# A change to a kernel

A Trainium2 kernel in Tile. Each change is traced through the code before it is run; then its result is given, and at the end why.

## The inputs

From the reference program:

~~~python
kernel_name = 'mk_perceiver_d2_seqx_r4_3cf217'
~~~

The reference program's inputs, by name, type and shape:

~~~text
x: float32 [128, 32, 256]
ctx_1024: float32 [128, 257, 256]
mask_BxSxS2_ik1: int32 [128, 32, 257]
L0_xattn_Wq: float32 [256, 256]
L0_xattn_bq: float32 [256]
L0_xattn_Wk: float32 [256, 256]
L0_xattn_bk: float32 [256]
L0_xattn_Wv: float32 [256, 256]
L0_xattn_bv: float32 [256]
L0_xattn_Wo: float32 [256, 256]
L0_xattn_bo: float32 [256]
L0_attn_W_in: float32 [512, 256]
L0_attn_conv_w: float32 [256, 3]
L0_attn_W_x: float32 [96, 256]
L0_attn_W_dt: float32 [256, 64]
L0_attn_b_dt: float32 [256]
L0_attn_A_log: float32 [256, 16]
L0_attn_D_param: float32 [256]
L0_attn_W_C: float32 [256, 16]
L0_attn_W_out: float32 [256, 256]
L0_ffn_w1: float32 [1024, 256]
L0_ffn_b1: float32 [1024]
L0_ffn_w2: float32 [256, 1024]
L0_ffn_b2: float32 [256]
L1_xattn_Wq: float32 [256, 256]
L1_xattn_Wk: float32 [256, 256]
L1_xattn_Wv: float32 [256, 256]
L1_xattn_Wo: float32 [256, 256]
L1_attn_w_qkv: float32 [256, 768]
L1_attn_w_proj: float32 [256, 256]
L1_attn_b_proj: float32 [256]
L1_ffn_switch_w: float32 [256, 8]
L1_ffn_switch_b: float32 [8]
L1_ffn_w1: float32 [8, 256, 1024]
L1_ffn_b1: float32 [8, 1024]
L1_ffn_w2: float32 [8, 1024, 256]
L1_ffn_b2: float32 [8, 256]
~~~

## The kernel

This version passes the check below. Parts that the changes do not touch are left out, as marked.

~~~python
from contextlib import ExitStack
from itertools import chain
import concourse.bass as bass
import concourse.tile as tile
from concourse import mybir
from concourse._compat import with_exitstack
F32 = mybir.dt.float32
F16 = mybir.dt.float16
F8 = mybir.dt.float8e4
I32 = mybir.dt.int32
U8 = mybir.dt.uint8
AF = mybir.ActivationFunctionType
ALU = mybir.AluOpType
AX = mybir.AxisListType
PSUM = bass.MemoryType.PSUM
B, S, D = 128, 32, 256
S2 = 257
H, DK = 16, 16
P = 128
NT = B * S
NTILE = NT // P
GB = 4
GT = GB * S
NG = B // GB
GTILE = GT // P
NSC = 512 // GT
NST, RANK = 16, 64
HID = 1024
NE, FF = 8, 1024
NEG = -1.0e9
BT = 256
NDYN = NT // BT - 1
NBLK = NE + NDYN
X_PROB, X_TOK, XROW = 2 * D, 2 * D + 1, 2 * D + 2
BIG = float(1 << 23)
CHUNKS = ((0, 86), (86, 86), (172, 86))
S2P = 258
V_BQ, V_BK, V_BV, V_BDT, V_D = 0, 2, 4, 6, 8
V_CONV, V_ALOG, V_FB1, V_MB1 = 10, 16, 48, 56
V_N = V_MB1 + NE * 8
R_BO, R_B2, R_BP, R_SB = 0, 256, 512, 768
R_N = 776
C_ID, C_M8, C_M4, C_PHI, C_RANK, C_SEL = 0, 128, 136, 140, 172, 180
C_N = C_SEL + NST * P
@with_exitstack
def perceiver_kernel(ctx: ExitStack, tc: tile.TileContext, a: dict, out: bass.AP):
    nc = tc.nc
    keep = ctx.enter_context(tc.tile_pool(name="keep", bufs=1))
    ps = ctx.enter_context(tc.tile_pool(name="ps", bufs=4, space=PSUM))
    cst = keep.tile([P, C_N], F32, tag="cst", name="cst")
    nc.sync.dma_start(cst, a["consts"])
    vec = keep.tile([P, V_N], F32, tag="vec", name="vec")
    nc.sync.dma_start(vec, a["vecs"])
    row = keep.tile([P, R_N], F32, tag="row", name="row")
# ... lines 55 to 58 left out
    mhalf = keep.tile([P, GTILE], F32, tag="mhalf", name="mhalf")
    nc.gpsimd.memset(mhalf, -0.5)
    def iota(name, shape, pattern, base=0, mul=0):
        n = keep.tile([P, *shape], I32, tag=name + "_i", name=name + "_i")
        nc.gpsimd.iota(n, pattern=pattern, base=base, channel_multiplier=mul)
        f = keep.tile([P, *shape], F32, tag=name, name=name)
        nc.gpsimd.tensor_copy(f, n)
        return f
    before = iota("before", [P], [[1, P]], 0, -1)
    nc.vector.tensor_single_scalar(before, before, 0.0, ALU.is_gt)
    ones = keep.tile([P, P], F32, tag="ones", name="ones")
# ... lines 70 to 75 left out
    carry = keep.tile([P, NE], F32, tag="carry", name="carry")
    nc.vector.tensor_copy(carry, ebase)
    dram = ctx.enter_context(tc.tile_pool(name="dram", bufs=1, space=bass.MemoryType.DRAM))
    xs = dram.tile([NE * NT, XROW], F32, tag="xs", name="xs")
    xs_rows = xs.rearrange("(e g p) x -> g p e x", e=NE, p=P)
    zero = keep.tile([P, XROW], F32, tag="zero", name="zero")
    nc.gpsimd.memset(zero, 0.0)
    def psum():
        return ps.tile([P, 512], F32, tag="ps", name="ps")
    def weave(*layers):
        layers = list(layers)
        while layers:
            for layer in list(layers):
                if next(layer, weave) is weave:
                    layers.remove(layer)
    def layernorm_t(pool, t0, n, dst):
        st = pool.tile([P, n, nc.vector.BN_STATS_DIM], F32, tag="ln_st", name="ln_st")
        mv = pool.tile([P, n, nc.vector.BN_AGGR_DIM], F32, tag="ln_mv", name="ln_mv")
        for i in range(n):
            nc.vector.bn_stats(st[:, i, :], x_of[t0 + i])
            nc.vector.bn_aggr(mv[:, i, :], st[:, i, :])
        ve = pool.tile([P, n], F32, tag="ln_ve", name="ln_ve")
        nc.gpsimd.tensor_scalar_add(ve, mv[:, :, 1], 1e-5)
        rs = pool.tile([P, n], F32, tag="ln_rs", name="ln_rs")
        nc.gpsimd.tensor_tensor(rs, ve, mhalf[:, :n], ALU.pow)
        for i in range(n):
            xn = pool.tile([P, D], F32, tag="ln_xn", name="ln_xn")
            nc.vector.tensor_scalar(
                xn, x_of[t0 + i], mv[:, i, 0:1], rs[:, i : i + 1], ALU.subtract, ALU.mult
            )
            yield
            pt = psum()
            for c in range(2):
                nc.tensor.transpose(pt[:, c * P : (c + 1) * P], xn[:, c * P : (c + 1) * P], ident)
            nc.scalar.copy(
                dst[:, :, i * P : (i + 1) * P], pt[:, : 2 * P].rearrange("p (c t) -> p c t", c=2)
            )
    groups = ExitStack()
    wp = groups.enter_context(tc.tile_pool(name="wp", bufs=1))
    def weight(name, k, n):
        w = wp.tile([P, k // P, n], F32, tag=name, name=name)
        nc.sync.dma_start(w, a[name].rearrange("(c p) n -> p c n", p=P))
        return w
    wq0, wk0, wv0, wo0 = (weight(f"L0_xattn_W{i}", D, D) for i in "qkvo")
    w_in = weight("L0_attn_W_in", D, 2 * D)
    w_x = weight("L0_attn_W_x", D, RANK + 2 * NST)
    w_dtc = wp.tile([RANK + NST, D], F32, tag="w_dtc", name="w_dtc")
# ... lines 123 to 125 left out
    w_out = weight("L0_attn_W_out", D, D)
    w1 = weight("L0_ffn_w1", D, HID)
    wq1, wk1, wv1, wo1 = (weight(f"L1_xattn_W{i}", D, D) for i in "qkvo")
    w_qkv = weight("L1_attn_w_qkv", D, 3 * D)
    w_proj = weight("L1_attn_w_proj", D, D)
    w2q = wp.tile([P, HID // P, D], F8, tag="w2q", name="w2q")
    with tc.tile_pool(name="w2raw", bufs=1) as raw:
        w2 = raw.tile([P, HID // P, D], F32, tag="w2", name="w2")
        nc.sync.dma_start(w2, a["L0_ffn_w2"].rearrange("(c p) n -> p c n", p=P))
        nc.scalar.activation(w2q, w2, AF.Copy, saturate=False)
    b2q = wp.tile([P, D], F16, tag="b2q", name="b2q")
    nc.vector.tensor_copy(b2q, row[:, R_B2 : R_B2 + D])
    sw = weight("L1_ffn_switch_w", D, NE)
    neg_a = wp.tile([P, 2 * NST], F32, tag="neg_a", name="neg_a")
    nc.scalar.activation(neg_a, vec[:, V_ALOG : V_ALOG + 2 * NST], AF.Exp)
    nc.vector.tensor_scalar_mul(neg_a, neg_a, -1.0)
    negs = wp.tile([P, 1], F32, tag="negs", name="negs")
    nc.gpsimd.memset(negs, NEG)
    fpar = wp.tile([P, 2], F32, tag="fpar", name="fpar")
    nc.vector.tensor_reduce(fpar, mask8.rearrange("p (a r) -> p r a", r=2), AX.X, ALU.add)
    fpar4 = wp.tile([P, 2], F32, tag="fpar4", name="fpar4")
    nc.vector.tensor_scalar_mul(fpar4, fpar, 0.25)
    tpar = wp.tile([P, 2], F32, tag="tpar", name="tpar")
# ... lines 149 to 151 left out
    pairs = wp.tile([P, 2, DK], F32, tag="pairs", name="pairs")
    nc.vector.tensor_copy(pairs, tpar.unsqueeze(2).to_broadcast([P, 2, DK]))
    bq4 = wp.tile([P, 2, 2], F32, tag="bq4", name="bq4")
# ... lines 155 to 160 left out
    phi = wp.tile([P, P], F32, tag="phi", name="phi")
# ... lines 162 to 165 left out
    with tc.tile_pool(name="bvraw", bufs=1) as raw:
        bvb = raw.tile([P, 2, P], F32, tag="bvb", name="bvb")
# ... lines 168 to 174 left out
    NA = 3
    decay = [wp.tile([P, NSC, GB, S], F32, tag=f"decay{i}", name=f"decay{i}") for i in range(NA)]
    for t in decay:
        nc.gpsimd.memset(t, 0.0)
    cx = groups.enter_context(tc.tile_pool(name="cx", bufs=9))
    xp = groups.enter_context(tc.tile_pool(name="xp", bufs=6))
    gp = groups.enter_context(tc.tile_pool(name="gp", bufs=1))
    bp = groups.enter_context(tc.tile_pool(name="bp", bufs=2))
    sc = groups.enter_context(tc.tile_pool(name="sc", bufs=2, space=PSUM))
    def keys_values(ctxt, wk, wv, bk):
        kt = bp.tile([P, 2, S2P], F32, tag="kt", name="kt")
        for m in range(2):
            pk = psum()
            for c in range(2):
                nc.tensor.matmul(
                    pk[:, :S2P],
                    wk[:, c, m * P : (m + 1) * P],
                    ctxt[:, c, :],
                    start=(c == 0),
                    stop=(c == 1),
                )
            if bk is None:
                nc.vector.tensor_copy(kt[:, m, :], pk[:, :S2P])
            else:
                nc.vector.tensor_scalar_add(kt[:, m, :], pk[:, :S2P], vec[:, bk + m : bk + m + 1])
        v = bp.tile([86, 3, D], F32, tag="v", name="v")
        pv = psum()
        for n, (k0, kn) in enumerate(CHUNKS):
            if n == 2:
                pv = psum()
            o = pv[:kn, (n % 2) * D : (n % 2 + 1) * D]
            for c in range(2):
                nc.tensor.matmul(
                    o,
                    ctxt[:, c, k0 : k0 + kn],
                    wv[:, c, :],
                    start=(c == 0),
                    stop=(c == 1),
                )
            if n == 1:
                nc.scalar.copy(v[:, 0:2, :], pv[:86, :].rearrange("p (n d) -> p n d", n=2))
            elif n == 2:
                nc.scalar.copy(v[:kn, 2, :], o)
        return kt, v
    def project(ot, t, w, bias_row=None):
        pp = psum()
        for c in range(2):
            nc.tensor.matmul(pp[:, :D], ot[:, c, :], w[:, c, :], start=(c == 0), stop=(c == 1))
        if bias_row is None:
            nc.vector.tensor_add(x_of[t], x_of[t], pp[:, :D])
        else:
            y = bp.tile([P, D], F32, tag="y", name="y")
            nc.vector.tensor_add(y, pp[:, :D], row[:, bias_row : bias_row + D])
            nc.gpsimd.tensor_add(x_of[t], x_of[t], y)
    def project_t(w, col, xt):
        pq = psum()[:, : 2 * GT]
        for m in range(2):
            for c in range(2):
                nc.tensor.matmul(
                    pq[:, m * GT : (m + 1) * GT],
                    w[:, c, col + m * P : col + (m + 1) * P],
                    xt[:, c, :],
                    start=(c == 0),
                    stop=(c == 1),
                )
        return pq
    def by_parity(pq, scale, bias=None):
        z = gp.tile([P, 2, GB, 2, S], F32, tag="qz", name="qz", bufs=3)
        for r in range(2):
            if bias is None:
                src = pq.rearrange("p (m b q) -> p m b q", m=2, b=GB)
                if r:
                    nc.vector.tensor_scalar_mul(z[:, :, :, r, :], src, scale[:, r : r + 1])
                else:
                    nc.scalar.activation(
                        z[:, :, :, r, :], src, AF.Copy, scale=scale[:, r : r + 1]
                    )
                continue
            for m in range(2):
                nc.scalar.activation(
                    z[:, m, :, r, :],
                    pq[:, m * GT : (m + 1) * GT].rearrange("p (b q) -> p b q", b=GB),
                    AF.Identity,
                    scale=scale[:, r : r + 1],
                    bias=bias[:, m, r : r + 1],
                )
        return z
    def pair(z, i, m, b):
        return z[32 * i : 32 * i + 32, m, b].rearrange("p r q -> p (r q)")
    def heads_out(po, pts, vs):
        for m in range(2):
            for n, (pt, v) in enumerate(zip(pts, vs)):
                for i in range(4):
                    nc.tensor.matmul(
                        po[32 * i : 32 * i + 32, m * 64 : (m + 1) * 64],
                        v[:, m * P + 32 * i : m * P + 32 * i + 32],
                        pt[:, i, m * 64 : (m + 1) * 64],
                        start=(n == 0),
                        stop=(n == len(vs) - 1),
                    )
    def own_heads(dst, po):
        src = [po[..., r, :] for r in range(2)]
        nc.vector.tensor_scalar_mul(dst, src[0], fpar[:, 0:1])
        nc.vector.scalar_tensor_tensor(dst, src[1], fpar[:, 1:2], dst, ALU.mult, ALU.add)
    def cross_attention_0(g, ctxts, masks):
        xt = gp.tile([P, 2, GT], F32, tag="xt", name="xt", bufs=3)
        yield from layernorm_t(bp, g * GTILE, GTILE, xt)
        qz = by_parity(project_t(wq0, 0, xt), fpar4, bq4)
        for t in range(GTILE):
            masked = bp.tile([P, 4, S2], U8, tag="masked", name="masked")
            nc.gpsimd.tensor_single_scalar(masked, masks[t], 0, ALU.is_gt)
            ot = bp.tile([P, 2, P], F32, tag="ot", name="ot")
            for j in range(4):
                kt, v = keys_values(ctxts[4 * t + j], wk0, wv0, V_BK)
                yield
                p = bp.tile([P, 4, S2], F32, tag="p", name="p")
                nmax = bp.tile([P, 4], F32, tag="nmax", name="nmax")
                sums = bp.tile([P, 4], F32, tag="sums", name="sums")
                for hf in range(2):
                    s = sc.tile([P, 2, 512], F32, tag="sc", name="sc")
# ... lines 295 to 318 left out
                            bias=nmax[:, i : i + 1],
                            accum_out=sums[:, i : i + 1],
                        )
                yield
                rinv = bp.tile([P, 4], F32, tag="rinv", name="rinv")
                nc.vector.reciprocal(rinv, sums)
                rmat = bp.tile([P, 4, 2 * DK], F32, tag="rmat", name="rmat")
                nc.gpsimd.tensor_tensor(
                    rmat,
                    pairs.rearrange("p r d -> p (r d)").unsqueeze(1).to_broadcast([P, 4, 2 * DK]),
# ... lines 329 to 331 left out
                pt = bp.tile([86, 3, 4, P], F32, tag="pt", name="pt")
                for n, (k0, kn) in enumerate(CHUNKS):
# ... lines 334 to 340 left out
                    if n == 1:
                        nc.vector.tensor_copy(dst, pp[:kn, :])
                    else:
                        nc.scalar.copy(dst, pp[:kn, :])
                yield
                po = psum()
                kns = [min(kn, S2 - k0) for k0, kn in CHUNKS]
                heads_out(
                    po,
                    [pt[:kn, n] for n, kn in enumerate(kns)],
                    [v[:kn, n, :] for n, kn in enumerate(kns)],
# ... lines 352 to 360 left out
                ri = bp.tile([P, P], F32, tag="ri", name="ri")
                nc.scalar.copy(ri, po[:, P : 2 * P])
                nc.vector.tensor_mul(ri, ri, po[:, :P])
                rv = ri.rearrange("p (m r q) -> p m r q", m=2, r=2)
                nc.gpsimd.tensor_add(
                    ot[:, :, 32 * j : 32 * j + 32], rv[:, :, 0, :], rv[:, :, 1, :]
                )
            yield
            project(ot, g * GTILE + t, wo0, bias_row=R_BO)
    def state_space(g):
        xt = gp.tile([P, 2, GT], F32, tag="xt", name="xt", bufs=3)
        yield from layernorm_t(bp, g * GTILE, GTILE, xt)
        def tmp(tag, shape=(P, 2, GT)):
            return gp.tile(list(shape), F32, tag=tag, name=tag)
        zs = tmp("zs", (P, GTILE, D))
        for i in range(GTILE):
            pz = psum()
# ... lines 378 to 382 left out
                    start=(c == 0),
                    stop=(c == 1),
                )
            nc.scalar.activation(zs[:, i, :], pz[:, :D], AF.Sigmoid)
            nc.vector.tensor_mul(zs[:, i, :], zs[:, i, :], pz[:, :D])
        yield
        xc = tmp("xc_y")
        nc.vector.tensor_copy(xc, project_t(w_in, 0, xt).rearrange("p (m t) -> p m t", m=2))
        cv = tmp("cv_l")
        for m in range(2):
            w = vec[:, V_CONV + 3 * m : V_CONV + 3 * m + 3]
            nc.vector.tensor_scalar_mul(cv[:, m, :], xc[:, m, :], w[:, 1:2])
            src = xc[:, m, :].rearrange("p (b t) -> p b t", t=S)
            dst = cv[:, m, :].rearrange("p (b t) -> p b t", t=S)
            nc.vector.scalar_tensor_tensor(
                dst[:, :, 1:], src[:, :, : S - 1], w[:, 0:1], dst[:, :, 1:], ALU.mult, ALU.add
            )
            nc.vector.scalar_tensor_tensor(
                dst[:, :, : S - 1], src[:, :, 1:], w[:, 2:3], dst[:, :, : S - 1], ALU.mult, ALU.add
            )
        xs = tmp("xs")
        nc.scalar.activation(xs, cv, AF.Sigmoid)
        nc.vector.tensor_mul(xs, xs, cv)
        yield
        pd = psum()
        for c in range(2):
            nc.tensor.matmul(
                pd[: RANK + NST, :GT],
                w_x[:, c, : RANK + NST],
# ... lines 412 to 425 left out
            )
        cp = tmp("cp", (RANK + NST, GT))[RANK:]
        nc.vector.tensor_copy(cp, pc[RANK : RANK + NST, :GT])
        yield
        pv = psum()
        for m in range(2):
            nc.tensor.matmul(
                pv[:, m * GT : (m + 1) * GT],
                w_dt[:, m * P : (m + 1) * P],
                db[:RANK, :],
                start=True,
                stop=True,
            )
        yield
        e = tmp("e")
        dt = tmp("dt")
        for m in range(2):
            bias = vec[:, V_BDT + m : V_BDT + m + 1]
            nc.scalar.activation(e[:, m, :], pv[:, m * GT : (m + 1) * GT], AF.Abs, bias=bias)
            nc.vector.tensor_scalar(
                dt[:, m, :], pv[:, m * GT : (m + 1) * GT], bias, 0.0, ALU.add, ALU.max
            )
        nc.scalar.activation(e, e, AF.Exp, scale=-1.0)
# ... lines 449 to 453 left out
        nc.vector.tensor_sub(l, l, u)
        nc.vector.scalar_tensor_tensor(dt, dt, 1e-5, l, ALU.add, ALU.add)
        nc.vector.tensor_mul(u, dt, xs)
        acc = [tmp(f"acc{m}", (P, NSC, GT)) for m in range(2)]
        for n in range(0, NST, NSC):
            yield
            pb = psum()
            for r in range(NSC):
                nc.tensor.matmul(
                    pb[:, r * GT : (r + 1) * GT],
                    cst[RANK : RANK + NST, C_SEL + (n + r) * P : C_SEL + (n + r + 1) * P],
# ... lines 465 to 468 left out
            for m in range(2):
# ... lines 470 to 478 left out
                bx = gp.tile([P, NSC, GT], F32, tag="bx", name="bx", bufs=2)
# ... lines 480 to 484 left out
                st = acc[m] if n == 0 else gp.tile([P, NSC, GT], F32, tag="st", name="st", bufs=2)
                nc.vector.tensor_tensor_scan(
# ... lines 487 to 490 left out
                    ALU.mult,
                    ALU.add,
                )
                if n:
                    nc.gpsimd.tensor_add(acc[m], acc[m], st)
        yield
        pcm = psum()
        for m in range(2):
            nc.tensor.matmul(
                pcm[:, m * GT : (m + 1) * GT],
                w_c[:, m * P : (m + 1) * P],
# ... lines 502 to 506 left out
        for m in range(2):
# ... lines 508 to 511 left out
            nc.vector.scalar_tensor_tensor(
                yt[:, m, :], xs[:, m, :], vec[:, V_D + m : V_D + m + 1], yt[:, m, :],
                ALU.mult, ALU.add,
            )
        for i in range(GTILE):
            yield
            po = psum()
            for c in range(2):
                nc.tensor.matmul(
                    po[:, :D],
                    yt[:, c, i * P : (i + 1) * P],
                    w_out[:, c, :],
# ... lines 524 to 526 left out
            y = bp.tile([P, D], F32, tag="y", name="y")
            nc.vector.tensor_mul(y, zs[:, i, :], po[:, :D])
            t = g * GTILE + i
            nc.gpsimd.tensor_add(x_of[t], x_of[t], y)
    def quantised_ffn(g):
        xt = gp.tile([P, 2, GT], F32, tag="xt", name="xt", bufs=3)
        yield from layernorm_t(bp, g * GTILE, GTILE, xt)
        hq = gp.tile([P, HID // P, GT], F8, tag="hq", name="hq")
        for f in range(0, HID // P, NSC):
            yield
            ph = psum()
            for r in range(NSC):
                for c in range(2):
                    nc.tensor.matmul(
                        ph[:, r * GT : (r + 1) * GT],
                        w1[:, c, (f + r) * P : (f + r + 1) * P],
                        xt[:, c, :],
                        start=(c == 0),
                        stop=(c == 1),
                    )
            for r in range(NSC):
                nc.scalar.activation(
                    hq[:, f + r, :],
                    ph[:, r * GT : (r + 1) * GT],
                    AF.Relu,
                    bias=vec[:, V_FB1 + f + r : V_FB1 + f + r + 1],
                    saturate=False,
                )
        for i in range(GTILE):
            yield
            po = psum()
            for f in range(HID // P):
                nc.tensor.matmul(
                    po[:, :D],
                    hq[:, f, i * P : (i + 1) * P],
                    w2q[:, f, :],
                    start=(f == 0),
                    stop=(f == HID // P - 1),
                )
            y16 = bp.tile([P, D], F16, tag="y16", name="y16")
            nc.vector.tensor_add(y16, po[:, :D], b2q)
            t = g * GTILE + i
            nc.vector.tensor_add(x_of[t], x_of[t], y16)
    def cross_attention_1(g, ctxts):
        xt = gp.tile([P, 2, GT], F32, tag="xt", name="xt", bufs=3)
        yield from layernorm_t(bp, g * GTILE, GTILE, xt)
        qz = by_parity(project_t(wq1, 0, xt), fpar4)
        for t in range(GTILE):
            ot = bp.tile([P, 2, P], F32, tag="ot", name="ot")
            for j in range(4):
                kt, v = keys_values(ctxts[4 * t + j], wk1, wv1, None)
                yield
                pt = bp.tile([86, 3, 4, P], F32, tag="pt", name="pt")
                for hf in range(2):
                    s = sc.tile([P, 2, 512], F32, tag="sc", name="sc")
                    for n, (k0, kn) in enumerate(CHUNKS):
                        for m in range(2):
                            for r in range(2):
                                i = 2 * hf + r
                                nc.tensor.matmul(
                                    s[:kn, r, n * P + m * 64 : n * P + (m + 1) * 64],
                                    kt[32 * i : 32 * i + 32, m, k0 : k0 + kn],
                                    pair(qz, i, m, 4 * t + j),
                                    start=True,
                                    stop=True,
                                )
                    nc.scalar.activation(
                        pt[:, :, 2 * hf : 2 * hf + 2, :].rearrange("p n r q -> p r n q"),
                        s[:86, :, : 3 * P].rearrange("p r (n q) -> p r n q", n=3),
                        AF.Sigmoid,
                    )
                yield
                po = psum()
                heads_out(po, [pt[:, n] for n in range(3)], [v[:, n, :] for n in range(3)])
                own_heads(
                    ot[:, :, 32 * j : 32 * j + 32],
                    po[:, :P].rearrange("p (m r q) -> p m r q", m=2, r=2),
                )
            yield
            project(ot, g * GTILE + t, wo1)
    def self_attention(g):
        xt = gp.tile([P, 2, GT], F32, tag="xt", name="xt", bufs=3)
        yield from layernorm_t(bp, g * GTILE, GTILE, xt)
        qt = gp.tile([P, 2, GT], F32, tag="qt", name="qt", bufs=2)
        nc.scalar.copy(
# ... lines 612 to 614 left out
        for i in range(GTILE):
# ... lines 616 to 623 left out
                )
            v = bp.tile([P, D], F32, tag="vs", name="vs")
            nc.scalar.copy(v, pv[:, :D])
            yield
            p = bp.tile([P, H, S], F32, tag="ps_", name="ps_", bufs=1)
            for hf in range(2):
                s = sc.tile([P, 2, 512], F32, tag="sc", name="sc")
# ... lines 631 to 643 left out
                nc.vector.scalar_tensor_tensor(
# ... lines 645 to 647 left out
                    phi.unsqueeze(1).to_broadcast([P, 2, P]),
                    ALU.mult,
                    ALU.add,
                )
            yield
            m = bp.tile([P, H], F32, tag="sm", name="sm")
            nc.vector.tensor_reduce(m, p, AX.X, ALU.max)
            nc.vector.tensor_sub(p, p, m.unsqueeze(2).to_broadcast([P, H, S]))
            nc.scalar.activation(p, p, AF.Exp)
            r = bp.tile([P, H], F32, tag="sr", name="sr")
            nc.vector.tensor_reduce(r, p, AX.X, ALU.add)
            nc.vector.reciprocal(r, r)
            nc.vector.tensor_mul(p, p, r.unsqueeze(2).to_broadcast([P, H, S]))
            pt = bp.tile([P, H * S], F32, tag="pts", name="pts", bufs=1)
            nc.vector.transpose(pt, p.rearrange("p h k -> p (h k)"))
            ot = bp.tile([P, 2, P], F32, tag="ot", name="ot")
            yield
            ptv = pt.rearrange("p (i q) -> p i q", i=4)
            for hf in range(2):
                s = sc.tile([P, 2, 512], F32, tag="sc", name="sc")
# ... lines 668 to 678 left out
                for m in range(2):
                    own_heads(
                        ot[:, m, hf * 64 : hf * 64 + 64].rearrange("p (b q) -> p b q", b=2),
                        s[:, :, m * 64 : (m + 1) * 64].rearrange("p b (o q) -> p b o q", o=2),
                    )
            yield
            project(ot, g * GTILE + i, w_proj, bias_row=R_BP)
    def route(g):
        for t in range(g * GTILE, (g + 1) * GTILE):
            xr = bp.tile([P, XROW], F32, tag="xr", name="xr", bufs=1)
            st = bp.tile([P, nc.vector.BN_STATS_DIM], F32, tag="r_st", name="r_st")
            mv = bp.tile([P, nc.vector.BN_AGGR_DIM], F32, tag="r_mv", name="r_mv")
            nc.vector.bn_stats(st, x_of[t])
            nc.vector.bn_aggr(mv, st)
            rs = bp.tile([P, 1], F32, tag="r_rs", name="r_rs")
# ... lines 694 to 697 left out
            )
            nc.gpsimd.tensor_copy(xr[:, D : 2 * D], x_of[t])
            nc.gpsimd.tensor_copy(xr[:, X_TOK : X_TOK + 1], token[:, t : t + 1])
            yield
            pt = psum()
            for c in range(2):
                nc.tensor.transpose(pt[:, c * P : (c + 1) * P], xr[:, c * P : (c + 1) * P], ident)
            xt = bp.tile([P, 2, P], F32, tag="r_xt", name="r_xt")
            nc.scalar.copy(xt, pt[:, : 2 * P].rearrange("p (c t) -> p c t", c=2))
            yield
            pl = psum()
            for c in range(2):
                nc.tensor.matmul(
                    pl[:, :NE], xt[:, c, :], sw[:, c, :], start=(c == 0), stop=(c == 1)
                )
            lg = bp.tile([P, NE], F32, tag="lg", name="lg")
            nc.vector.tensor_add(lg, pl[:, :NE], row[:, R_SB : R_SB + NE])
            m = bp.tile([P, 1], F32, tag="r_m", name="r_m")
            nc.vector.tensor_reduce(m, lg, AX.X, ALU.max, negate=True)
            r = bp.tile([P, 1], F32, tag="r_r", name="r_r")
# ... lines 718 to 722 left out
            hot = bp.tile([P, NE], F32, tag="hot", name="hot")
            nc.vector.scalar_tensor_tensor(
                hot, lg, prob, cst[:, C_RANK : C_RANK + NE], ALU.is_equal, ALU.mult
            )
            nc.vector.tensor_reduce(m, hot, AX.X, ALU.max)
            nc.vector.tensor_scalar(hot, hot, m, None, ALU.is_equal)
            yield
            pc = psum()
            nc.tensor.matmul(pc[:, :NE], before, hot, start=True, stop=True)
            nc.tensor.matmul(pc[:, NE : 2 * NE], ones, hot, start=True, stop=True)
            at = bp.tile([P, NE], F32, tag="at", name="at")
            nc.vector.tensor_add(at, pc[:, :NE], carry)
            nc.vector.tensor_mul(at, at, hot)
            pos = bp.tile([P, 1], F32, tag="pos", name="pos")
            nc.vector.tensor_reduce(pos, at, AX.X, ALU.add)
            pos_i = bp.tile([P, 1], I32, tag="pos_i", name="pos_i")
# ... lines 739 to 747 left out
            )
            tc.declare_no_dep(sent.ins, group="xs", reason="rows of different tokens")
            tc.add_to_no_dep_group("xs", sent.ins)
    def load(g):
        ctxts, masks = [], []
        for t in range(g * GTILE, (g + 1) * GTILE):
            x_of[t] = xp.tile([P, D], F32, tag="x", name="x")
            nc.sync.dma_start(x_of[t], a["x"][t * P : (t + 1) * P, :])
            raw = bp.tile([P, 4, S2], I32, tag="mraw", name="mraw")
            for h in range(4):
                nc.scalar.dma_start(
                    raw[32 * h : 32 * h + 32],
                    a["mask"][4 * t : 4 * t + 4].rearrange("b q k -> q b k"),
                )
            masks.append(raw)
            fill = nc.sync.dma_start(
                xs_rows[t], zero.unsqueeze(1).to_broadcast([P, NE, XROW])
            )
            tc.declare_no_dep(fill.ins, group="xs", reason="rows of later tokens")
        for b in range(g * GB, (g + 1) * GB):
            ctxt = cx.tile([P, 2, S2P], F32, tag="ctxt", name="ctxt")
            nc.gpsimd.memset(ctxt[:, :, S2:], 0.0)
            nc.sync.dma_start(
                ctxt[:, :, :S2], a["ctx"][:, b * S2 : (b + 1) * S2].rearrange("(c p) k -> p c k", p=P)
            )
            ctxts.append(ctxt)
        return ctxts, masks
    loaded = {0: load(0), 1: load(1)}
    weave(cross_attention_0(0, *loaded[0]))
    for g in range(NG):
        ahead = [cross_attention_0(g + 1, *loaded[g + 1])] if g + 1 < NG else []
        weave(chain(state_space(g), quantised_ffn(g)), *ahead)
        if g + 2 < NG:
            loaded[g + 2] = load(g + 2)
        behind = [chain(self_attention(g - 1), route(g - 1))] if g else []
        weave(cross_attention_1(g, loaded.pop(g)[0]), *behind)
    weave(chain(self_attention(NG - 1), route(NG - 1)))
    groups.close()
    mo = ctx.enter_context(tc.tile_pool(name="mo", bufs=1))
    mw = ctx.enter_context(tc.tile_pool(name="mw", bufs=5))
    mt = ctx.enter_context(tc.tile_pool(name="mt", bufs=3))
    ph_pool = ctx.enter_context(tc.tile_pool(name="ph", bufs=4, space=PSUM))
    def weights(w1, w2, b2):
        w1e = mw.tile([P, 2, FF], F32, tag="w1e", name="w1e")
        nc.sync.dma_start(w1e, w1.rearrange("(c p) f -> p c f", p=P))
        w2e = mw.tile([P, FF // P, D], F32, tag="w2e", name="w2e")
        nc.sync.dma_start(w2e, w2.rearrange("(c p) d -> p c d", p=P))
        b2e = mw.tile([P, D], F32, tag="b2e", name="b2e")
        nc.sync.dma_start(b2e, b2.to_broadcast([P, D]))
        return w1e, w2e, b2e
    def tab(name, shape, dt=F32):
        return mo.tile([P, *shape], dt, tag=name, name=name)
    def bc(ap, shape):
        return ap.to_broadcast([P, *shape])
    cnt = tab("cnt", [NE])
# ... lines 803 to 821 left out
    nc.vector.tensor_mul(oh, oh, lt)
    def chosen(name, per_expert):
        nc.vector.tensor_mul(lt, oh, bc(per_expert.unsqueeze(1), [NDYN, NE]))
        r = tab(name, [NDYN])
        nc.vector.tensor_reduce(r, lt, AX.X, ALU.add)
        return r
# ... lines 828 to 840 left out
    slot = tab("slot", [NBLK, BT // P])
# ... lines 842 to 869 left out
    for bl in range(NBLK):
# ... lines 871 to 883 left out
        xt = mt.tile([P, 2, BT], F32, tag="xtm", name="xtm")
        got = []
        for i in range(BT // P):
            gt = mt.tile([P, XROW], F32, tag="gt", name="gt", bufs=6)
# ... lines 888 to 902 left out
            to = mt.tile([P, 1], I32, tag="to", name="to", bufs=6)
            nc.vector.tensor_tensor(to, gt[:, X_TOK : X_TOK + 1], past[:, bl, i : i + 1], ALU.max)
            got.append((gt, to))
        gl = mt.tile([P, FF // P, BT], F32, tag="gl", name="gl", bufs=2)
        for f in range(FF // P):
            ph = ph_pool.tile([P, BT], F32, tag="ph", name="ph")
# ... lines 909 to 919 left out
        for i in range(BT // P):
# ... lines 921 to 930 left out
            y = mt.tile([P, D], F32, tag="ym", name="ym")
# ... lines 932 to 945 left out
def _constants():
# ... lines 947 to 954 left out
    c[:, C_PHI : C_PHI + S] = np.tile(np.log(np.exp(-dist) + np.float32(1e-8)), (4, 1))
# ... lines 956 to 959 left out
def kernel(**inputs):
# ... lines 961 to 963 left out
    i = {k: np.asarray(v) for k, v in inputs.items()}
    def cols(v):
        v = v.reshape(v.shape[0] // P, P, -1)
        return v.transpose(1, 0, 2).reshape(P, -1)
# ... lines 968 to 1003 left out
    for name, v in arrays.items():
        v = np.ascontiguousarray(v)
        given[f"in_{name}"] = v
        args[name] = nc.dram_tensor(
            f"in_{name}", v.shape, mybir.dt.from_np(v.dtype), kind="ExternalInput"
        ).ap()
    out = nc.dram_tensor("out_0", (NT, D), F32, kind="ExternalOutput").ap()
# ... lines 1011 to 1015 left out
~~~

## The check

Each version is built for the chip and then run in the instruction-level simulator with its race detector on. The run must end, and the outputs must be finite and agree with the reference within bounds. A version can fail by a data race, a semaphore race, a deadlock, NaN or inf, wrong values, a read of memory that it has not written, or a refusal by the build. The simulator fills memory that was never written with NaN and refuses most reads of bytes that still belong to an earlier tile. Tile gives a tile its slot at its first write; tiles of one tag take their slots in the order in which the code first writes them, while other ready work may be reordered; a deadlock over slots is found when the kernel is built.

## Change 1, to the kernel above

~~~diff
--- before.py
+++ after.py
@@ -82,12 +82,6 @@
     nc.gpsimd.memset(zero, 0.0)
     def psum():
         return ps.tile([P, 512], F32, tag="ps", name="ps")
-    def weave(*layers):
-        layers = list(layers)
-        while layers:
-            for layer in list(layers):
-                if next(layer, weave) is weave:
-                    layers.remove(layer)
     def layernorm_t(pool, t0, n, dst):
         st = pool.tile([P, n, nc.vector.BN_STATS_DIM], F32, tag="ln_st", name="ln_st")
         mv = pool.tile([P, n, nc.vector.BN_AGGR_DIM], F32, tag="ln_mv", name="ln_mv")
@@ -103,7 +97,7 @@
             nc.vector.tensor_scalar(
                 xn, x_of[t0 + i], mv[:, i, 0:1], rs[:, i : i + 1], ALU.subtract, ALU.mult
             )
-            yield
+            yield True
             pt = psum()
             for c in range(2):
                 nc.tensor.transpose(pt[:, c * P : (c + 1) * P], xn[:, c * P : (c + 1) * P], ident)
@@ -136,6 +130,14 @@
     b2q = wp.tile([P, D], F16, tag="b2q", name="b2q")
     nc.vector.tensor_copy(b2q, row[:, R_B2 : R_B2 + D])
     sw = weight("L1_ffn_switch_w", D, NE)
+    conv = wp.tile([P, 6], F32, tag="conv", name="conv")
+    nc.vector.tensor_scalar_mul(conv, vec[:, V_CONV : V_CONV + 6], 0.5)
+    nc.vector.tensor_scalar_mul(w_out, w_out, 0.5)
+    nc.vector.tensor_scalar_mul(wv1, wv1, 0.5)
+    NPT = 2
+    pts1 = [wp.tile([86, 4, 6, 65], F32, tag=f"pt1{i}", name=f"pt1{i}") for i in range(NPT)]
+    for t in pts1:
+        nc.gpsimd.memset(t, 1.0)
     neg_a = wp.tile([P, 2 * NST], F32, tag="neg_a", name="neg_a")
     nc.scalar.activation(neg_a, vec[:, V_ALOG : V_ALOG + 2 * NST], AF.Exp)
     nc.vector.tensor_scalar_mul(neg_a, neg_a, -1.0)
@@ -176,7 +178,7 @@
     decay = [wp.tile([P, NSC, GB, S], F32, tag=f"decay{i}", name=f"decay{i}") for i in range(NA)]
     for t in decay:
         nc.gpsimd.memset(t, 0.0)
-    cx = groups.enter_context(tc.tile_pool(name="cx", bufs=9))
+    cx = groups.enter_context(tc.tile_pool(name="cx", bufs=6))
     xp = groups.enter_context(tc.tile_pool(name="xp", bufs=6))
     gp = groups.enter_context(tc.tile_pool(name="gp", bufs=1))
     bp = groups.enter_context(tc.tile_pool(name="bp", bufs=2))
@@ -276,7 +278,9 @@
         src = [po[..., r, :] for r in range(2)]
         nc.vector.tensor_scalar_mul(dst, src[0], fpar[:, 0:1])
         nc.vector.scalar_tensor_tensor(dst, src[1], fpar[:, 1:2], dst, ALU.mult, ALU.add)
-    def cross_attention_0(g, ctxts, masks):
+    def cross_attention_0(g):
+        masks = load(g)
+        ctxts = contexts(g)
         xt = gp.tile([P, 2, GT], F32, tag="xt", name="xt", bufs=3)
         yield from layernorm_t(bp, g * GTILE, GTILE, xt)
         qz = by_parity(project_t(wq0, 0, xt), fpar4, bq4)
@@ -285,8 +289,8 @@
             nc.gpsimd.tensor_single_scalar(masked, masks[t], 0, ALU.is_gt)
             ot = bp.tile([P, 2, P], F32, tag="ot", name="ot")
             for j in range(4):
-                kt, v = keys_values(ctxts[4 * t + j], wk0, wv0, V_BK)
-                yield
+                kt, v = keys_values(next(ctxts), wk0, wv0, V_BK)
+                yield True
                 p = bp.tile([P, 4, S2], F32, tag="p", name="p")
                 nmax = bp.tile([P, 4], F32, tag="nmax", name="nmax")
                 sums = bp.tile([P, 4], F32, tag="sums", name="sums")
@@ -319,7 +323,7 @@
                             bias=nmax[:, i : i + 1],
                             accum_out=sums[:, i : i + 1],
                         )
-                yield
+                yield True
                 rinv = bp.tile([P, 4], F32, tag="rinv", name="rinv")
                 nc.vector.reciprocal(rinv, sums)
                 rmat = bp.tile([P, 4, 2 * DK], F32, tag="rmat", name="rmat")
@@ -342,7 +346,7 @@
                         nc.vector.tensor_copy(dst, pp[:kn, :])
                     else:
                         nc.scalar.copy(dst, pp[:kn, :])
-                yield
+                yield True
                 po = psum()
                 kns = [min(kn, S2 - k0) for k0, kn in CHUNKS]
                 heads_out(
@@ -365,7 +369,7 @@
                 nc.gpsimd.tensor_add(
                     ot[:, :, 32 * j : 32 * j + 32], rv[:, :, 0, :], rv[:, :, 1, :]
                 )
-            yield
+            yield True
             project(ot, g * GTILE + t, wo0, bias_row=R_BO)
     def state_space(g):
         xt = gp.tile([P, 2, GT], F32, tag="xt", name="xt", bufs=3)
@@ -383,14 +387,16 @@
                     start=(c == 0),
                     stop=(c == 1),
                 )
-            nc.scalar.activation(zs[:, i, :], pz[:, :D], AF.Sigmoid)
-            nc.vector.tensor_mul(zs[:, i, :], zs[:, i, :], pz[:, :D])
-        yield
+            nc.scalar.activation(zs[:, i, :], pz[:, :D], AF.Tanh, scale=0.5)
+            nc.vector.scalar_tensor_tensor(
+                zs[:, i, :], zs[:, i, :], 1.0, pz[:, :D], ALU.add, ALU.mult
+            )
+        yield True
         xc = tmp("xc_y")
         nc.vector.tensor_copy(xc, project_t(w_in, 0, xt).rearrange("p (m t) -> p m t", m=2))
         cv = tmp("cv_l")
         for m in range(2):
-            w = vec[:, V_CONV + 3 * m : V_CONV + 3 * m + 3]
+            w = conv[:, 3 * m : 3 * m + 3]
             nc.vector.tensor_scalar_mul(cv[:, m, :], xc[:, m, :], w[:, 1:2])
             src = xc[:, m, :].rearrange("p (b t) -> p b t", t=S)
             dst = cv[:, m, :].rearrange("p (b t) -> p b t", t=S)
@@ -401,9 +407,9 @@
                 dst[:, :, : S - 1], src[:, :, 1:], w[:, 2:3], dst[:, :, : S - 1], ALU.mult, ALU.add
             )
         xs = tmp("xs")
-        nc.scalar.activation(xs, cv, AF.Sigmoid)
-        nc.vector.tensor_mul(xs, xs, cv)
-        yield
+        nc.scalar.activation(xs, cv, AF.Tanh)
+        nc.vector.scalar_tensor_tensor(xs, xs, 1.0, cv, ALU.add, ALU.mult)
+        yield True
         pd = psum()
         for c in range(2):
             nc.tensor.matmul(
@@ -426,7 +432,7 @@
             )
         cp = tmp("cp", (RANK + NST, GT))[RANK:]
         nc.vector.tensor_copy(cp, pc[RANK : RANK + NST, :GT])
-        yield
+        yield True
         pv = psum()
         for m in range(2):
             nc.tensor.matmul(
@@ -436,7 +442,7 @@
                 start=True,
                 stop=True,
             )
-        yield
+        yield True
         e = tmp("e")
         dt = tmp("dt")
         for m in range(2):
@@ -456,7 +462,7 @@
         nc.vector.tensor_mul(u, dt, xs)
         acc = [tmp(f"acc{m}", (P, NSC, GT)) for m in range(2)]
         for n in range(0, NST, NSC):
-            yield
+            yield True
             pb = psum()
             for r in range(NSC):
                 nc.tensor.matmul(
@@ -493,7 +499,7 @@
                 )
                 if n:
                     nc.gpsimd.tensor_add(acc[m], acc[m], st)
-        yield
+        yield True
         pcm = psum()
         for m in range(2):
             nc.tensor.matmul(
@@ -514,7 +520,7 @@
                 ALU.mult, ALU.add,
             )
         for i in range(GTILE):
-            yield
+            yield True
             po = psum()
             for c in range(2):
                 nc.tensor.matmul(
@@ -533,7 +539,7 @@
         yield from layernorm_t(bp, g * GTILE, GTILE, xt)
         hq = gp.tile([P, HID // P, GT], F8, tag="hq", name="hq")
         for f in range(0, HID // P, NSC):
-            yield
+            yield True
             ph = psum()
             for r in range(NSC):
                 for c in range(2):
@@ -553,7 +559,7 @@
                     saturate=False,
                 )
         for i in range(GTILE):
-            yield
+            yield True
             po = psum()
             for f in range(HID // P):
                 nc.tensor.matmul(
@@ -567,16 +573,17 @@
             nc.vector.tensor_add(y16, po[:, :D], b2q)
             t = g * GTILE + i
             nc.vector.tensor_add(x_of[t], x_of[t], y16)
-    def cross_attention_1(g, ctxts):
+    def cross_attention_1(g):
+        ctxts = contexts(g)
         xt = gp.tile([P, 2, GT], F32, tag="xt", name="xt", bufs=3)
         yield from layernorm_t(bp, g * GTILE, GTILE, xt)
         qz = by_parity(project_t(wq1, 0, xt), fpar4)
         for t in range(GTILE):
             ot = bp.tile([P, 2, P], F32, tag="ot", name="ot")
             for j in range(4):
-                kt, v = keys_values(ctxts[4 * t + j], wk1, wv1, None)
-                yield
-                pt = bp.tile([86, 3, 4, P], F32, tag="pt", name="pt")
+                kt, v = keys_values(next(ctxts), wk1, wv1, None)
+                yield True
+                pt = pts1[j % NPT]
                 for hf in range(2):
                     s = sc.tile([P, 2, 512], F32, tag="sc", name="sc")
                     for n, (k0, kn) in enumerate(CHUNKS):
@@ -591,18 +598,28 @@
                                     stop=True,
                                 )
                     nc.scalar.activation(
-                        pt[:, :, 2 * hf : 2 * hf + 2, :].rearrange("p n r q -> p r n q"),
-                        s[:86, :, : 3 * P].rearrange("p r (n q) -> p r n q", n=3),
-                        AF.Sigmoid,
+                        pt[:, 2 * hf : 2 * hf + 2, :, :64],
+                        s[:86, :, : 3 * P].rearrange("p r (n q) -> p r n q", n=6),
+                        AF.Tanh,
+                        scale=0.5,
                     )
-                yield
+                yield True
                 po = psum()
-                heads_out(po, [pt[:, n] for n in range(3)], [v[:, n, :] for n in range(3)])
-                own_heads(
-                    ot[:, :, 32 * j : 32 * j + 32],
-                    po[:, :P].rearrange("p (m r q) -> p m r q", m=2, r=2),
-                )
-            yield
+                for m in range(2):
+                    for n in range(3):
+                        for i in range(4):
+                            nc.tensor.matmul(
+                                po[32 * i : 32 * i + 32, m * 65 : (m + 1) * 65],
+                                v[:, n, m * P + 32 * i : m * P + 32 * i + 32],
+                                pt[:, i, 2 * n + m, :],
+                                start=(n == 0),
+                                stop=(n == 2),
+                            )
+                pv = po[:, : 2 * 65].rearrange("p (m c) -> p m c", m=2)
+                dst = ot[:, :, 32 * j : 32 * j + 32]
+                own_heads(dst, pv[:, :, :64].rearrange("p m (r q) -> p m r q", r=2))
+                nc.vector.tensor_add(dst, dst, pv[:, :, 64:].to_broadcast([P, 2, S]))
+            yield True
             project(ot, g * GTILE + t, wo1)
     def self_attention(g):
         xt = gp.tile([P, 2, GT], F32, tag="xt", name="xt", bufs=3)
@@ -624,7 +641,7 @@
                 )
             v = bp.tile([P, D], F32, tag="vs", name="vs")
             nc.scalar.copy(v, pv[:, :D])
-            yield
+            yield True
             p = bp.tile([P, H, S], F32, tag="ps_", name="ps_", bufs=1)
             for hf in range(2):
                 s = sc.tile([P, 2, 512], F32, tag="sc", name="sc")
@@ -649,7 +666,7 @@
                     ALU.mult,
                     ALU.add,
                 )
-            yield
+            yield True
             m = bp.tile([P, H], F32, tag="sm", name="sm")
             nc.vector.tensor_reduce(m, p, AX.X, ALU.max)
             nc.vector.tensor_sub(p, p, m.unsqueeze(2).to_broadcast([P, H, S]))
@@ -661,7 +678,7 @@
             pt = bp.tile([P, H * S], F32, tag="pts", name="pts", bufs=1)
             nc.vector.transpose(pt, p.rearrange("p h k -> p (h k)"))
             ot = bp.tile([P, 2, P], F32, tag="ot", name="ot")
-            yield
+            yield True
             ptv = pt.rearrange("p (i q) -> p i q", i=4)
             for hf in range(2):
                 s = sc.tile([P, 2, 512], F32, tag="sc", name="sc")
@@ -681,7 +698,7 @@
                         ot[:, m, hf * 64 : hf * 64 + 64].rearrange("p (b q) -> p b q", b=2),
                         s[:, :, m * 64 : (m + 1) * 64].rearrange("p b (o q) -> p b o q", o=2),
                     )
-            yield
+            yield True
             project(ot, g * GTILE + i, w_proj, bias_row=R_BP)
     def route(g):
         for t in range(g * GTILE, (g + 1) * GTILE):
@@ -698,13 +715,13 @@
             )
             nc.gpsimd.tensor_copy(xr[:, D : 2 * D], x_of[t])
             nc.gpsimd.tensor_copy(xr[:, X_TOK : X_TOK + 1], token[:, t : t + 1])
-            yield
+            yield True
             pt = psum()
             for c in range(2):
                 nc.tensor.transpose(pt[:, c * P : (c + 1) * P], xr[:, c * P : (c + 1) * P], ident)
             xt = bp.tile([P, 2, P], F32, tag="r_xt", name="r_xt")
             nc.scalar.copy(xt, pt[:, : 2 * P].rearrange("p (c t) -> p c t", c=2))
-            yield
+            yield True
             pl = psum()
             for c in range(2):
                 nc.tensor.matmul(
@@ -726,7 +743,7 @@
             )
             nc.vector.tensor_reduce(m, hot, AX.X, ALU.max)
             nc.vector.tensor_scalar(hot, hot, m, None, ALU.is_equal)
-            yield
+            yield True
             pc = psum()
             nc.tensor.matmul(pc[:, :NE], before, hot, start=True, stop=True)
             nc.tensor.matmul(pc[:, NE : 2 * NE], ones, hot, start=True, stop=True)
@@ -749,13 +766,13 @@
             tc.declare_no_dep(sent.ins, group="xs", reason="rows of different tokens")
             tc.add_to_no_dep_group("xs", sent.ins)
     def load(g):
-        ctxts, masks = [], []
+        masks = []
         for t in range(g * GTILE, (g + 1) * GTILE):
             x_of[t] = xp.tile([P, D], F32, tag="x", name="x")
             nc.sync.dma_start(x_of[t], a["x"][t * P : (t + 1) * P, :])
             raw = bp.tile([P, 4, S2], I32, tag="mraw", name="mraw")
             for h in range(4):
-                nc.scalar.dma_start(
+                nc.gpsimd.dma_start(
                     raw[32 * h : 32 * h + 32],
                     a["mask"][4 * t : 4 * t + 4].rearrange("b q k -> q b k"),
                 )
@@ -764,24 +781,39 @@
                 xs_rows[t], zero.unsqueeze(1).to_broadcast([P, NE, XROW])
             )
             tc.declare_no_dep(fill.ins, group="xs", reason="rows of later tokens")
+        return masks
+    def contexts(g):
+        ahead = []
         for b in range(g * GB, (g + 1) * GB):
             ctxt = cx.tile([P, 2, S2P], F32, tag="ctxt", name="ctxt")
             nc.gpsimd.memset(ctxt[:, :, S2:], 0.0)
             nc.sync.dma_start(
-                ctxt[:, :, :S2], a["ctx"][:, b * S2 : (b + 1) * S2].rearrange("(c p) k -> p c k", p=P)
-            )
-            ctxts.append(ctxt)
-        return ctxts, masks
-    loaded = {0: load(0), 1: load(1)}
-    weave(cross_attention_0(0, *loaded[0]))
-    for g in range(NG):
-        ahead = [cross_attention_0(g + 1, *loaded[g + 1])] if g + 1 < NG else []
-        weave(chain(state_space(g), quantised_ffn(g)), *ahead)
-        if g + 2 < NG:
-            loaded[g + 2] = load(g + 2)
-        behind = [chain(self_attention(g - 1), route(g - 1))] if g else []
-        weave(cross_attention_1(g, loaded.pop(g)[0]), *behind)
-    weave(chain(self_attention(NG - 1), route(NG - 1)))
+                ctxt[:, :, :S2],
+                a["ctx"][:, b * S2 : (b + 1) * S2].rearrange("(c p) k -> p c k", p=P),
+            )
+            ahead.append(ctxt)
+            if len(ahead) > 1:
+                yield ahead.pop(0)
+        yield from ahead
+    STAGES = (
+        cross_attention_0,
+        lambda g: chain(state_space(g), quantised_ffn(g)),
+        cross_attention_1,
+        lambda g: chain(self_attention(g), route(g)),
+    )
+    steps = [1] * len(STAGES)
+    for period in range(NG + len(STAGES) - 1):
+        layers = {
+            n: stage(period - n) for n, stage in enumerate(STAGES) if 0 <= period - n < NG
+        }
+        done = dict.fromkeys(layers, 0)
+        while layers:
+            n = min(layers, key=lambda n: (done[n] + 1) / steps[n])
+            if next(layers[n], None) is None:
+                del layers[n]
+                steps[n] = max(done[n], 1)
+            else:
+                done[n] += 1
     groups.close()
     mo = ctx.enter_context(tc.tile_pool(name="mo", bufs=1))
     mw = ctx.enter_context(tc.tile_pool(name="mw", bufs=5))
~~~

### Trace

1. Hunks in order.
 - `weave` is removed.
 - Every printed `yield` in a stage becomes `yield True`.
 - New `conv` [P,6]; `w_out` and `wv1` are scaled in place by 0.5.
 - `pts1`: two [86,4,6,65] tiles, memset to 1.0.
 - `cx` goes from 9 to 6 bufs.
 - `cross_attention_0` calls `load` and `contexts` itself.
 - `state_space` takes Tanh forms of its two Sigmoids (tags zs, xs).
 - `cross_attention_1` uses `pts1`, Tanh, and 65-column matmuls into `po`.
 - The mask DMA moves to gpsimd.
 - `contexts` becomes a generator with one tile of prefetch.
 - The driver runs four stages of four groups at once, choosing by `(done[n] + 1) / steps[n]`.

2. Constants: GT = 4*32 = 128, GTILE = 1, NG = 32, NSC = 4. A stage ends when `next(layers[n], None) is None`, so a bare yield would end it early. The printed yields are 1 in layernorm, 4 in `cross_attention_0`, 7 in `state_space`, 2 in `quantised_ffn`, 3 in `cross_attention_1`, 4 in `self_attention`, 3 in `route`. Each has its hunk, so no printed stage is cut short.

3. Values in `state_space`: silu(x) = x/2*(1+tanh(x/2)). `conv` is half the weights, so cv is x/2 and `(tanh(cv)+1)*cv` is silu. For zs, `(tanh(z/2)+1)*z` is twice silu, and the halved `w_out` takes it back. Closed.

4. Values in `cross_attention_1`: sigmoid(s) = (tanh(s/2)+1)/2. `wv1` carries the half. Column 64 of `pts1` stays 1.0, because the activation writes only `:64`, so output column 64 is the sum of v over keys. Score column n*128 + m*64 is index 2n+m of the six, which matches `pt[:, i, 2 * n + m, :]`. The padding key has zero context and v has no bias there, so its row adds 0. `po` uses 130 of 512 columns in one bank. The two m ranges are disjoint and their groups run one after the other. Closed.

5. Contexts: each generator holds at most two or three `ctxt` tiles, and two stages use them, which `bufs=6` covers. For x, group p is loaded in period p and last read in period p+3: four live tiles against six. Closed.

6. Space: `pts1` adds 2*4*6*65*4 = 12480 bytes per partition and `cx` gives back 3*2*258*4 = 6192. The total cannot be formed, since tiles are left out.

7. The schedule. Yields per stage: `cross_attention_0` 1+4*3+1 = 14. State space is 1+4+4+1+1 = 11 and the ffn is 1+2+1 = 4, so stage 1 has 15. `cross_attention_1` has 1+4*2+1 = 10. `self_attention` plus `route` has 5+3 = 8. Period 0 runs stage 0 alone and sets steps[0] = 14. In periods 1, 2 and 3 the new stage has steps = 1, so its first call has key 1 and comes after the others have reached done = steps on ties; its second has key 2, so it runs nearly alone. At period 4 all four counts are 14, 15, 10, 8 and the stages truly interleave.

8. `ln_xn`, bufs 2: in period 4 stage 1 writes at key 1/15, stage 0 at 1/14, stage 2 at 1/10, stage 3 at 1/8. The third write comes in code before the first tile's transposes (key 2/15). Is this a cycle? Those transposes need only a `ps` slot, whose earlier users do not depend on the blocked write. Other ready work may go ahead, so the first tile is released. No cycle here.

9. `xt`, bufs 3: it spans one yield in `state_space` and two in the ffn. In the two cross-attention stages it is written and read in the same call. The printed reads never need a fourth slot.

10. `ot`, in `bp` with bufs=2, is used under one tag by three stages: `ot = bp.tile([P, 2, P], F32, tag="ot", name="ot")`. The first writes in period 4:
 - stage 0: the j=0 `nc.gpsimd.tensor_add(ot[:, :, 32 * j ...` in call 5, key 5/14 = 0.357. The last read is `project` in call 15, key 1.07.
 - stage 2: `own_heads(dst, ...)` for j=0 in call 4, key 0.4. The last read is `project` in call 11, key 1.1.
 - stage 3: `own_heads(ot[:, m, ...` in call 5, key 5/8 = 0.625.
 So the third tile asks for a slot while both slots are held to the end of their stages. Before the change, `self_attention` ran only beside `cross_attention_1`, and `cross_attention_0` ran beside the state space and ffn: two at most.

11. Can the holders still finish while stage 3 waits? Stage 3's blocked instruction is `nc.vector.tensor_scalar_mul(dst, src[0], fpar[:, 0:1])`, reading `s`, a tile of `sc`: `tc.tile_pool(name="sc", bufs=2, space=PSUM)`. In that call the loop `for hf in range(2)` takes two `sc` tiles, and each is read by an `own_heads` into `ot`. Both `sc` slots therefore stay held until the `ot` slot comes.

12. Do the holders still need `sc`? Stage 0 takes two `sc` tiles per j in calls 3, 6, 9, 12 (keys 0.214, 0.429, 0.643, 0.857). Calls 9 and 12 lie after 0.625, so their first writes stand behind stage 3's in the tag order. Stage 2 takes `sc` in calls 3, 5, 7, 9 (0.3, 0.5, 0.7, 0.9); calls 7 and 9 lie after too. Neither can reach `project` without them, and `project` reads all four j slices of `ot`.

13. Cycle: stage 3's `own_heads` waits for an `ot` slot. That waits for `project` of stage 0 or stage 2, which waits for their remaining scores. Those wait for an `sc` slot, and those slots wait for stage 3's `own_heads`. Reordering of other ready work does not help, because the `sc` first writes keep code order.

14. Could the left-out lines break it? Lines 668 to 678 fill `s`, but the printed `own_heads` read and the printed tile lines make the hold and the demand. An extra yield would shift keys, not remove three long-lived `ot` tiles. The last `ot` reads in the cross attentions are the printed `project` calls after the j loops.

15. Remaining places: `kt` and `v` have two users, one live tile each, against two slots. `p`, `nmax`, `sums` and the tag `pt` in `bp` are now stage 0's alone. `qz` has two users with bufs=3. None adds a cycle.

16. Weighing: the arithmetic holds, and the space total is unformed but not shown to be over. The cycle of `ot` and `sc` is met from period 4 on and follows from printed lines, so the forecast is a slot deadlock found at the build.

Verdict before the run: it deadlocks (chance of passing: 6 in 100).

### Result

The version deadlocked.

~~~text
DeadlockException: Deadlock detected!
Tile masked_5970 (needed by I-5971, InstTensorScalarPtr from kernel.py::289) is waiting for a slot of tag 'masked' (without tag= or offset=, a tile's tag is its name) of pool 'bp' (bufs=2); all of that tag's slots are held by masked_3592, masked_4781.
Tile mraw_8285 (needed by I-8286, InstDMACopy from kernel.py::775) is waiting for a slot of tag 'mraw' (without tag= or offset=, a tile's tag is its name) of pool 'bp' (bufs=2); all of that tag's slots are held by mraw_5907, mraw_7096.
Tile x_7094 (needed by I-7095, InstDMACopy from kernel.py::772) is waiting for a slot of tag 'x' (without tag= or offset=, a tile's tag is its name) of pool 'xp' (bufs=6); all of that tag's slots are held by x_1326, x_2338, x_3527, x_4716, x_5905, x_647.
Tile ctxt_5008 (needed by I-5009, InstMemset from kernel.py::789) is waiting for a slot of tag 'ctxt' (without tag= or offset=, a tile's tag is its name) of pool 'cx' (bufs=6); all of that tag's slots are held by ctxt_4105, ctxt_4179, ctxt_4784, ctxt_4787, ctxt_4840, ctxt_4843.
Tile ot_4048 (needed by I-4219, InstTensorScalarPtr from kernel.py::279) is waiting for a slot of tag 'ot' (without tag= or offset=, a tile's tag is its name) of pool 'bp' (bufs=2); all of that tag's slots are held by ot_3594, ot_3650.
Tile sc_4247 (needed by I-4248, InstMatmult from kernel.py::302) is waiting for a slot of tag 'sc' (without tag= or offset=, a tile's tag is its name) of pool 'sc' (bufs=2); all of that tag's slots are held by sc_4202, sc_4223.
If the tiles on a line above must be live at the same time, raise bufs= for their tag or give some of them another tag.
  line 1043, in kernel: with tile.TileContext(nc) as tc:
~~~

## Trying a fix

Steps 10 to 13 found it: `ot_4048` waits behind `ot_3594` and `ot_3650`, while `sc_4202` and `sc_4223` keep `sc_4247` waiting. A repair must supply a third `ot` slot; a separate tag for `self_attention` cuts the cycle, leaving two slots for two stages.

~~~diff
--- before.py
+++ after.py
@@ -678,5 +678,5 @@
             pt = bp.tile([P, H * S], F32, tag="pts", name="pts", bufs=1)
             nc.vector.transpose(pt, p.rearrange("p h k -> p (h k)"))
-            ot = bp.tile([P, 2, P], F32, tag="ot", name="ot")
+            ot = bp.tile([P, 2, P], F32, tag="ot_s", name="ot_s", bufs=1)
             yield True
             ptv = pt.rearrange("p (i q) -> p i q", i=4)
~~~

Each stage makes one `ot` per period and ends it with `project` in that period, so two slots serve the cross attentions and one serves `self_attention`. Its `own_heads` can then release `sc`. The price is 1024 bytes per partition, with an unformed total. The `ln_xn` crowding of step 8 stays, but the message names no such tile in the deadlock. Among printed tags no other count exceeds its slots, so passing is likely. Chance of passing: 86 in 100.

The patched version passed the check.

The run confirms that the build now ends and the outputs hold; it was not run on a chip. The patch cures the fault and gives up 1024 bytes and a second slot for `self_attention`. "Each stage makes one `ot`" is false: `state_space` and `quantised_ffn` make none. "must supply a third `ot` slot" is too strong: a driver that overlaps at most two `ot` users, as before the change, needs only two slots. `ln_xn` stays at four writers on two slots.

## Why change 1 failed

First writes within a tag keep code order, and a slot comes free only after its tile's last use. So a stage that waits for one tag while it holds all slots of another stops every stage that needs the second tag to finish. The check states the first rule. Before the change, `weave` overlapped at most two `ot` users, so two slots were enough.

On a chip. The build stops while the instructions are being ordered, so no program exists and nothing reaches a chip.

The trace in hindsight. The verdict was right. Steps 10 to 13 decided it, and they hold. The spacing of the `x` ids (679, 1012, then 1189 repeated) fits period 4, since the full-width period repeats. The message settles the doubt of step 14: the left-out lines did not break the cycle. Step 15's "`qz` has two users" counts printed callers, as part of `self_attention` is left out; `qz` is absent from the message. Step 6 left the space total open; the patched version, 1024 bytes larger in `bp`, was built and passed, so the total fits.

To carry over. When a change makes more generators run interleaved, count for each shared tag how many stages can hold a tile at once, and check whether the stage left waiting holds slots of another tag that those stages still need.
